# A change to a kernel

A Trainium2 kernel in raw Bass. Each change is traced through the code before it is run; then its result is given, and at the end why.

## The inputs

From the reference program:

~~~python
kernel_name = 'mk_vit_tower_d1_tok_img512_r4_a40001'
~~~

The reference program's inputs, by name, type and shape:

~~~text
x: float32 [16, 96, 96, 3]
L0_tok_conv_w: float32 [16, 16, 15, 128]
L0_tok_conv_b: float32 [128]
L0_tok_gamma: float32 [128]
L0_tok_beta: float32 [128]
L0_tok_dense_w: float32 [128, 128]
L0_tok_dense_b: float32 [128]
L0_attn_Wq: float32 [4, 128, 128]
L0_attn_Wk: float32 [4, 128, 128]
L0_attn_Wv: float32 [4, 128, 128]
L0_attn_rms_w: float32 [4, 8, 16]
L0_attn_Wo: float32 [4, 128, 128]
L0_attn_bo: float32 [4, 128]
L0_attn_diffw: float32 [4]
L0_attn_g_ffn: float32 [4, 128]
L0_attn_b_ffn: float32 [4, 128]
L0_attn_W1: float32 [4, 512, 128]
L0_attn_b1: float32 [4, 512]
L0_attn_W2: float32 [4, 128, 512]
L0_attn_b2: float32 [4, 128]
L0_attn_g_f: float32 [128]
L0_attn_b_f: float32 [128]
L0_ffn_switch_w: float32 [16, 128]
L0_ffn_switch_b: float32 [16]
L0_ffn_expert_w: float32 [16, 128, 128]
L0_ffn_expert_b: float32 [16, 128]
~~~

## The kernel

This version passes the check below. Parts that the changes do not touch are left out, as marked.

~~~python
from contextlib import ExitStack
import numpy as np
import concourse.bass as bass
from concourse import mybir
F32 = mybir.dt.float32
BF16 = mybir.dt.bfloat16
ALU = mybir.AluOpType
ACT = mybir.ActivationFunctionType
AX_X = mybir.AxisListType.X
IMGS, SIDE, CH, PATCH = 16, 96, 3, 16
GRID = SIDE // PATCH
SEQ = GRID * GRID
TOK = IMGS * SEQ
D = 128
LAYERS, HEADS, MLP, EXPERTS = 4, 8, 512, 16
EDIM = D // HEADS
FDIM = EDIM // 2
CAPACITY = int(1.2 * TOK / EXPERTS)
EPS_TOK, EPS_LN, EPS_RMS = 1e-3, 1e-5, 1.1920929e-07
PAIRS = IMGS // 2
HALF = TOK // 2
HPAIR = PAIRS // 2
CHUNK = 96
HCH = HALF // CHUNK
RCH = 2 * SEQ
HSUB = HEADS * 2 // 2
MC = MLP // D
WIN = PATCH + 2
RHO = 6
ROWG = WIN // RHO
KWIN = RHO * WIN
ROWPITCH = SIDE * CH + 48
TOKROWS = IMGS * GRID
C_IDENT, C_MEAN, C_SAMEIMG, C_SUMIMG = 0, 128, 256, 384
C_RMS, C_SUB, C_SELQ, C_CUM, C_ONE = 416, 418, 426, 462, 558
C_RANK, C_TOP, C_BOT, C_POW, C_END = 654, 670, 671, 672, 676
V_BO, V_G, V_B, V_B2, V_B1, V_RMS = 0, 4, 8, 12, 16, 32
V_CONVB, V_GAMMA, V_BETA, V_DENSEB, V_GF, V_BF, V_END = 40, 41, 42, 43, 44, 45, 46
L_BO, L_G, L_B, L_B2, L_B1, L_RMS, L_NDW, L_OMD, L_END = 0, 1, 2, 3, 4, 8, 12, 13, 14
def constants():
    c = np.zeros((128, C_END), np.float32)
# ... lines 42 to 59 left out
    def __init__(self, eng, sem):
        self.eng, self.sem, self.base, self.n = eng, sem, 0, 0
    def step(self, ins, meanwhile=None):
        self.n += 1
        ins.then_inc(self.sem, 1)
        if meanwhile:
            meanwhile()
        self.eng.wait_ge(self.sem, self.base + self.n)
    def rebase(self, base):
        self.base, self.n = base, 0
DVE_BEFORE, DVE_LAYER = 6, 18
def vit_tower(nc, x, conv_w, conv_b, gamma, beta, dense_w, dense_b, Wq, Wk, Wv, rms_w, Wo, bo, diffw,
              g_ffn, b_ffn, W1, b1, W2, b2, g_f, b_f, switch_w, switch_b, expert_w, expert_b, consts, out):
    ctx = ExitStack()
    with ctx:
        def sb(name, shape, dt=F32):
            return ctx.enter_context(nc.sbuf_tensor(name, shape, dt))
        def sem(name):
            return ctx.enter_context(nc.semaphore(name))
        ps = ctx.enter_context(nc.psum_tensor("ps", [128, 8, 512], F32))
# ... lines 80 to 89 left out
        params = sb("params", [128, LAYERS, L_END])
        lp = sb("lp", [128, L_END])
        lrms = sb("lrms", [128, 4])
        imgbuf = sb("imgbuf", [128, WIN * ROWPITCH])
# ... lines 94 to 100 left out
        X = sb("X", [128, TOK])
# ... lines 102 to 109 left out
        nqkvo = sb("nqkvo", [128, 4, 128])
        nW1 = sb("nW1", [128, MC, 128])
        nW2 = sb("nW2", [128, MC, 128])
        nWo2 = sb("nWo2", [128, 2, 4, 2, EDIM])
        tqkv = sb("tqkv", [128, 3, 128])
        tWo = sb("tWo", [128, 2, 2, 128])
        tW1 = sb("tW1", [128, MC, 128])
        tW2 = sb("tW2", [128, MC, 128])
        b1e = sb("b1e", [128, MC])
        qS = sb("qS", [128, 2, 2, HPAIR, SEQ])
        kSb = sb("kSb", [128, 2, 2, HPAIR, SEQ], BF16)
# ... lines 121 to 133 left out
        table = sb("table", [1, 1])
        gact = sb("gact", [128, 2, MC, HALF])
        swn = sb("swn", [EXPERTS, 128])
        swT = sb("swT", [128, EXPERTS])
# ... lines 138 to 141 left out
        NCH = TOK // CHUNK
# ... lines 143 to 153 left out
        names = """in_x0 in_x1 in_x2 in_top in_bot in_w0 in_w1 in_w2 in_w3 in_w4 in_c in_vec in_rms in_dense in_sw in_layer in_exp out_done
            halo_zero w_zero w_zero_p att_zero ximg_ok win_done xT_tr xT_cp weff_done conv_done dense_done
            cstb_done vec_tr vcol_done params_done lp_ready lrms_ready dvc
            ln_src ln_mean ln_cent ln_sq ln_stat ln_var ln_rs ln_rb h_done x_ready
            tr_qkv tr_wo tr_w1 tr_w2 wo_dup w_qkv w_o w_1 w_2 b1_ps b1_done
            qk_proj v_proj qk_ev v_ev q_sb k_sb qx_done qx_act kx_done sc_max sc_read nmax_done dmax_done scores_done exp_done pv_done
            o_done osq_done wo_ps rms_ps rms_ms rms_r rms_rb wo_sb ffn1 gelu_done ffn2
            sw_tr swT_done exp_tr exp_cp_a exp_cp_v lg_ps lg_done eg_done oh_done cum_ps route_done route_tr routeT_done
            mask_ps xm_done exp_ps rp_ps rp_sb y_done y_tr fin_a fin_v acopy""".split()
        S = {n: sem(n) for n in names}
        def half(t):
            return slice(HALF * t, HALF * t + HALF)
        def of_image(tokens, j):
            return tokens.rearrange("p (a j q) -> p a j q", j=2, q=SEQ)[:, :, j, :]
        def cols(bank, n, rows=slice(0, 128), at=0):
            return ps[rows, bank, at:at + n]
        SHIFTS = [(1, 1), (1, 0), (1, 2), (0, 1), (2, 1)]
        BANK_QKV = [(0, 1, 6), (4, 5, 7)]
        BANK_VALUE = [6, 7, 6, 7, 6, 6, 6, 1]
        BANK_NORM = [6, 7]
        BANK_POST = [7, 0]
        BANK_WO = [7, 1]
        BANK_UP = [2, 3, 4, 5, 1, 2, 3, 4]
        SPREAD_DVE = [6, 4]
        NTR = ROWG * CH * 2
        def load_shifted(eng, g, landed):
            du, dv = SHIFTS[g]
            for r in range(RHO):
                a0 = 1 if r < du else 0
                i0 = RHO * a0 + r - du
                n = (PATCH - 1 - i0) // RHO + 1
                dst = wshift[WIN * r + dv:WIN * r + dv + PATCH, g, a0:a0 + n, :]
                src = conv_w[i0::RHO, :, CH * g:CH * g + CH, :].rearrange("i j c d -> j i (c d)")
                eng.dma_start(dst, src).then_inc(landed, 16)
        block = ctx.enter_context(nc.Block())
        @block.sync
        def _(sp):
# ... lines 191 to 212 left out
            def load_layer(l):
                for n, w in enumerate((Wq, Wk, Wv, Wo)):
                    sp.dma_start(nqkvo[:, n, :], w[bass.ds(l, 1), :, :].rearrange("l a b -> (l a) b")).then_inc(S["in_layer"], 16)
                sp.dma_start(nW1[:, :, :], W1[bass.ds(l, 1), :, :].rearrange("l (m p) d -> p (l m) d", p=128)).then_inc(S["in_layer"], 16)
                sp.dma_start(nW2[:, :, :], W2[bass.ds(l, 1), :, :].rearrange("l p (m k) -> p (l m) k", m=MC)).then_inc(S["in_layer"], 16)
            load_layer(0)
            with sp.Fori(1, LAYERS) as l:
# ... lines 220 to 227 left out
        def _(pool):
# ... lines 229 to 244 left out
            def power(n, t):
                pool.wait_ge(S["ln_var"], 2 * n + t + 1)
                nc.gpsimd.tensor_tensor(rs[:, t, 0:HCH], ms[:, t, 0:HCH], cst[0:CHUNK, C_POW:C_POW + HCH],
                                        ALU.pow).then_inc(S["ln_rs"], 1)
# ... lines 249 to 252 left out
            def twice_wo(l):
                pool.wait_ge(S["in_layer"], 96 * l + 96)
                ones_of_heads = cst[:, C_ONE:C_ONE + EDIM].rearrange("p (h e) -> p h e", h=1).broadcast_to([128, HEADS, EDIM])
                for j in range(2):
                    cols_of_heads = nqkvo[:, 3, :].rearrange("p (h e) -> p h e", e=EDIM)
                    nc.gpsimd.tensor_tensor(nWo2[:, :, :, j, :].rearrange("p s c e -> p (s c) e"),
                                            cols_of_heads, ones_of_heads, ALU.mult).then_inc(S["wo_dup"], 1)
            def layer(l, last=False):
                def diagonal(p):
                    pool.wait_ge(S["nmax_done"], PAIRS * l + p + 1)
                    if p >= 2:
                        pool.wait_ge(S["scores_done"], PAIRS * l + p - 1)
                    nc.gpsimd.tensor_tensor(dmax[:, p % 2, :, :], selq_b.rearrange("p (a q) -> p a q", a=1).broadcast_to([128, 2 * HSUB, SEQ]),
                                            nmax[:, p % 2, :].rearrange("p (a q) -> p a q", q=1).broadcast_to([128, 2 * HSUB, SEQ]),
                                            ALU.mult).then_inc(S["dmax_done"], 1)
                def inverse_rms(t):
                    pool.wait_ge(S["rms_ms"], 2 * l + t + 1)
                    nc.gpsimd.tensor_tensor(rs[0:RCH, t, 0:4], ms[0:RCH, t, 0:4], cst[0:RCH, C_POW:C_POW + 4],
                                            ALU.pow).then_inc(S["rms_r"], 1)
# ... lines 272 to 281 left out
            with pool.Fori(0, LAYERS - 1) as l:
                layer(l)
            layer(LAYERS - 1, last=True)
            for n in (LAYERS + 2, LAYERS + 3):
                for t in range(2):
                    power(n, t)
        @block.scalar
        def _(act):
# ... lines 290 to 301 left out
            def square(n, t):
                act.wait_ge(S["ln_cent"], 2 * n + t + 1)
                nc.scalar.activation(sq[:, half(t)], xc[:, half(t)], ACT.Square).then_inc(S["ln_sq"], 1)
# ... lines 305 to 308 left out
            def copy_wqkv(l):
                act.wait_ge(S["tr_qkv"], l + 1)
                nc.scalar.copy(tqkv[:, :, :], cols(4, 384)).then_inc(S["w_qkv"], 1)
            def spread_act(l, t):
                act.wait_ge(S["q_sb"], 2 * l + t + 1)
                pr = slice(HPAIR * t, HPAIR * t + HPAIR)
                for a in range(SPREAD_DVE[t], HSUB):
                    ins = nc.scalar.activation(qx[:, pr, :, a, :].rearrange("p a u q -> p u a q"), qS[:, t, :, :, :],
                                               ACT.Copy, scale=cst[:, C_SUB + a:C_SUB + a + 1])
                ins.then_inc(S["qx_act"], 1)
# ... lines 319 to 333 left out
            def copy_v(l, t):
                bv = BANK_QKV[t][2]
                act.wait_ge(S["v_proj"], 2 * l + t + 1)
                pr = slice(HPAIR * t, HPAIR * t + HPAIR)
                for j in range(2):
                    r = slice(64 * j, 64 * j + SEQ)
                    ins = nc.scalar.copy(vd[r, pr, :, j, :], cols(bv, 512, r).rearrange("p (a h e) -> p a h e", a=HPAIR, h=HEADS))
                ins.then_inc(S["v_ev"], 1)
            def layer(l, last=False):
                act.wait_ge(S["tr_w1"], l + 1)
                nc.scalar.copy(tW1[:, :, :], cols(2, 512)).then_inc(S["w_1"], 1)
                act.wait_ge(S["tr_w2"], l + 1)
                nc.scalar.copy(tW2[:, :, :], cols(3, 512)).then_inc(S["w_2"], 1)
                copy_v(l, 0)
                copy_qk(l, 1)
                def exps(p):
                    b = 2 + 2 * (p % 2)
                    act.wait_ge(S["scores_done"], PAIRS * l + p + 1)
                    if p >= 2:
                        act.wait_ge(S["pv_done"], PAIRS * l + p - 1)
                    nc.scalar.activation(pT[:, p % 2, :, :], ps[:, b:b + 2, 0:HALF], ACT.Exp,
                                         scale=float(FDIM) ** -0.5).then_inc(S["exp_done"], 1)
                def square_heads(p):
                    act.wait_ge(S["o_done"], PAIRS * l + p + 1)
                    nc.scalar.activation(osq[:, :, p, :], o[:, :, p, :], ACT.Square).then_inc(S["osq_done"], 1)
                def copy_out(t):
                    act.wait_ge(S["wo_ps"], 2 * l + t + 1)
                    nc.scalar.activation(ao[:, t, :], cols(BANK_WO[t], HALF), ACT.Copy, scale=lp[:, L_OMD:L_OMD + 1]).then_inc(S["wo_sb"], 1)
                def gelu(t, m):
                    act.wait_ge(S["ffn1"], 2 * MC * l + MC * t + m + 1)
                    nc.scalar.activation(gact[:, t, m, :], cols(BANK_UP[MC * t + m], HALF), ACT.Gelu,
                                         bias=b1e[:, m:m + 1]).then_inc(S["gelu_done"], 1)
                exps(0)
# ... lines 367 to 391 left out
                gelu(0, 3)
                for m in range(MC):
                    gelu(1, m)
                if not last:
# ... lines 396 to 400 left out
            with act.Fori(0, LAYERS - 1) as l:
                layer(l)
            layer(LAYERS - 1, last=True)
            for t in range(2):
                square(LAYERS + 2, t)
# ... lines 406 to 419 left out
        def _(dve):
# ... lines 421 to 451 left out
            def center(n, t, src, bank=BANK_NORM):
                dve.wait_ge(S["ln_mean"], 2 * n + t + 1)
                nc.vector.tensor_tensor(xc[:, half(t)], src[:, half(t)], cols(bank[t], HALF), ALU.subtract).then_inc(S["ln_cent"], 1)
            def variance(n, t, eps, bank=BANK_NORM):
                dve.wait_ge(S["ln_stat"], 2 * n + t + 1)
                nc.vector.tensor_scalar(ms[:, t, 0:HCH], cols(bank[t], HCH, slice(0, CHUNK), 300), eps, None, ALU.add).then_inc(S["ln_var"], 1)
            def token_norm(t):
                dve.wait_ge(S["ln_rb"], t + 1)
                chain.step(nc.vector.scalar_tensor_tensor(hn[:, half(t)], xc[:, half(t)], vcol[:, V_GAMMA:V_GAMMA + 1],
                                                          cols(6 + t, HALF), ALU.mult, ALU.mult))
                nc.vector.tensor_scalar(hn[:, half(t)], hn[:, half(t)], vcol[:, V_BETA:V_BETA + 1], None, ALU.add).then_inc(S["h_done"], 1)
            def conv_bias(t):
                dve.wait_ge(S["conv_done"], t + 1)
                nc.vector.tensor_scalar(X1[:, half(t)], cols(6 + t, HALF), vcol[:, V_CONVB:V_CONVB + 1], None, ALU.add).then_inc(S["ln_src"], 1)
            def dense_bias(t):
                dve.wait_ge(S["dense_done"], t + 1)
                nc.vector.tensor_scalar(H0[:, half(t)], cols(t, HALF), vcol[:, V_DENSEB:V_DENSEB + 1], None, ALU.add).then_inc(S["ln_src"], 1)
            def scale_only(t):
                dve.wait_ge(S["ln_rb"], 2 + t + 1)
                nc.vector.tensor_tensor(X[:, half(t)], xc[:, half(t)], cols(6 + t, HALF), ALU.mult).then_inc(S["x_ready"], 1)
# ... lines 472 to 486 left out
            nc.vector.tensor_copy(params[:, :, 0:4].rearrange("p l k -> p k l"), vcol[:, 0:16].rearrange("p (k l) -> p k l", k=4))
            nc.vector.tensor_copy(params[:, :, L_B1:L_B1 + MC], vcol[:, V_B1:V_B1 + 16].rearrange("p (l m) -> p l m", l=LAYERS))
            for s in range(2):
                for j in range(2):
# ... lines 491 to 500 left out
            def spread(l, t, queries, keys):
                pr = slice(HPAIR * t, HPAIR * t + HPAIR)
                for buf, src, done, end in ((qx, qS, queries, SPREAD_DVE[t]), (kxb, kSb, keys, HSUB)):
                    for a in done:
                        ins = nc.vector.tensor_scalar(buf[:, pr, :, a, :].rearrange("p a u q -> p u a q"), src[:, t, :, :, :],
                                                      cst[:, C_SUB + a:C_SUB + a + 1], None, ALU.mult)
                        if a == end - 1:
                            ins.then_inc(S["qx_done" if buf is qx else "kx_done"], 1)
            def keys_bf16(l, t):
                dve.wait_ge(S["qk_proj"], 2 * l + t + 1)
                nc.vector.tensor_copy(kSb[:, t, :, :, :], cols(BANK_QKV[t][1], HALF).rearrange("p (u a q) -> p u a q", u=2, q=SEQ)).then_inc(S["k_sb"], 1)
                dve.wait_ge(S["k_sb"], 2 * l + t + 1)
            def rms_weights(l):
                nc.vector.tensor_copy(lrms[:, :], params[:, bass.ds(l, 1), L_RMS:L_RMS + 4].rearrange("p l k -> p (l k)")).then_inc(S["lrms_ready"], 1)
            def scaled_wo(l):
                dve.wait_ge(S["lrms_ready"], l + 1)
                dve.wait_ge(S["tr_wo"], l + 1)
                for s in range(2):
                    for j in range(2):
                        k = 2 * s + j
                        ins = nc.vector.tensor_scalar(tWo[:, s, j, :], cols(5, 128, at=128 * s), lrms[:, k:k + 1], None, ALU.mult)
                ins.then_inc(S["w_o"], 1)
            def layer(l, last=False):
                chain.rebase(DVE_LAYER * l + DVE_BEFORE)
                dve.wait_ge(S["x_ready"], 2 * l + 2)
                nc.vector.tensor_copy(lp[:, :], params[:, bass.ds(l, 1), :].rearrange("p l k -> p (l k)")).then_inc(S["lp_ready"], 1)
                def maxima(p):
                    dve.wait_ge(S["sc_max"], PAIRS * l + p + 1)
                    if p >= 2:
                        dve.wait_ge(S["dmax_done"], PAIRS * l + p - 1)
                    nc.vector.tensor_reduce(nmax[:, p % 2, :], ps[:, 0:2, 0:HALF].rearrange("p u (a k) -> p u a k", k=SEQ),
                                            AX_X, ALU.max, negate=True).then_inc(S["nmax_done"], 1)
                def normalize(p, meanwhile=None):
                    b = BANK_VALUE[p]
                    dve.wait_ge(S["pv_done"], PAIRS * l + p + 1)
                    sums = cols(b, 144, at=144).rearrange("p (s i q) -> p s i q", s=2, i=2)
                    vals = cols(b, 144).rearrange("p (s i q) -> p s i q", s=2, i=2)
                    r, w = rden[:, p % 2], on[:, p % 2]
                    chain.step(nc.vector.reciprocal(r, sums), meanwhile)
                    chain.step(nc.vector.tensor_tensor(w, vals, r, ALU.mult))
                    nc.vector.scalar_tensor_tensor(o[:, :, p, :], w[:, :, 1, :], lp[:, L_NDW:L_NDW + 1], w[:, :, 0, :],
                                                   ALU.mult, ALU.add).then_inc(S["o_done"], 1)
                def mean_square(t):
                    dve.wait_ge(S["rms_ps"], 2 * l + t + 1)
                    nc.vector.tensor_scalar(ms[0:RCH, t, :], cols(BANK_POST[t], 4, slice(0, RCH), 300), EPS_RMS, None, ALU.add).then_inc(S["rms_ms"], 1)
                def add_attention(t):
                    dve.wait_ge(S["wo_sb"], 2 * l + t + 1)
                    dve.wait_ge(S["rms_rb"], 2 * l + t + 1)
                    chain.step(nc.vector.tensor_tensor(xa[:, t, :], ao[:, t, :], cols(BANK_POST[t], HALF), ALU.mult))
                    nc.vector.scalar_tensor_tensor(X1[:, half(t)], xa[:, t, :], lp[:, L_BO:L_BO + 1], X[:, half(t)],
                                                   ALU.add, ALU.add).then_inc(S["ln_src"], 1)
                def scale_norm(t):
                    dve.wait_ge(S["ln_rb"], 2 * l + 4 + t + 1)
                    nc.vector.scalar_tensor_tensor(hn[:, half(t)], xc[:, half(t)], lp[:, L_G:L_G + 1], cols(BANK_POST[t], HALF),
                                                   ALU.mult, ALU.mult).then_inc(S["h_done"], 1)
                dve.wait_ge(S["q_sb"], 2 * l + 1)
# ... lines 557 to 578 left out
                normalize(7, lambda: variance(l + 2, 0, EPS_LN, BANK_POST))
                dve.wait_ge(S["b1_ps"], l + 1)
                nc.vector.tensor_tensor(b1e[:, :], lp[:, L_B1:L_B1 + MC], cols(5, MC), ALU.add).then_inc(S["b1_done"], 1)
                mean_square(1)
                scale_norm(0)
# ... lines 584 to 589 left out
                def add_mlp(t):
                    dve.wait_ge(S["ffn2"], 2 * l + t + 1)
                    nc.vector.scalar_tensor_tensor(X[:, half(t)], cols(6 + t, HALF), lp[:, L_B2:L_B2 + 1], X1[:, half(t)],
                                                   ALU.add, ALU.add).then_inc(S["x_ready"], 1)
                add_mlp(0)
# ... lines 595 to 604 left out
            with dve.Fori(0, LAYERS - 1) as l:
                layer(l)
            layer(LAYERS - 1, last=True)
            chain.rebase(DVE_LAYER * LAYERS + DVE_BEFORE)
            n = LAYERS + 2
# ... lines 610 to 632 left out
            def over(v):
                return v.rearrange("p (c e) -> p c e", e=1).broadcast_to([CHUNK, NCH, EXPERTS])
# ... lines 635 to 667 left out
            dve.wait_ge(S["rp_sb"], 1)
            dve.wait_ge(S["exp_ps"], EXPERTS + 1)
            for t in range(2):
                chain.step(nc.vector.tensor_tensor(hn[:, half(t)], rpb[:, half(t)], cols(6 + t, HALF), ALU.mult))
                nc.vector.tensor_tensor(hn[:, half(t)], hn[:, half(t)], X1[:, half(t)], ALU.add).then_inc(S["y_done"], 1)
            dve.wait_ge(S["y_tr"], 2)
            nc.vector.tensor_copy(fin[:, HCH:NCH, :], cols(3, HCH * 128, slice(0, CHUNK))).then_inc(S["fin_v"], 1)
        @block.tensor
        def _(pe):
            mm = nc.tensor.matmul
            def turn(dst, src, k):
                return nc.tensor.transpose(dst, src, ident[0:k, 0:k])
            pe.wait_ge(S["in_c"], 16)
            for g in range(NTR):
                pe.wait_ge(S["win_done"], g // 2 + 1)
                if g >= 6:
                    pe.wait_ge(S["xT_cp"], g - 5)
                for w in range(3):
                    ins = turn(cols(g % 6, TOKROWS, slice(0, KWIN), TOKROWS * w), xwin[:, 3 * g + w, :], TOKROWS)
                ins.then_inc(S["xT_tr"], 1)
            pe.wait_ge(S["xT_cp"], NTR)
            def conv(t, chunks):
                for k in chunks:
                    pe.wait_ge(S["weff_done"], k // CH + 1)
                    ins = mm(cols(6 + t, HALF), wshift[:, 0, k // CH, D * (k % CH):D * (k % CH) + D],
                             xT[:, k, :, 48 * t:48 * t + 48].rearrange("p w n -> p n w"), start=(k == 0), stop=(k == ROWG * CH - 1))
                if k == ROWG * CH - 1:
                    ins.then_inc(S["conv_done"], 1)
            def mean(n, t, src, ready, value, bank=BANK_NORM):
                pe.wait_ge(ready, value)
                mm(cols(bank[t], HALF), meanw, src[:, half(t)], start=True, stop=True).then_inc(S["ln_mean"], 1)
            def stat(n, t, bank=BANK_NORM):
                pe.wait_ge(S["ln_sq"], 2 * n + t + 1)
                for c in range(HCH):
                    ins = mm(cols(bank[t], 1, slice(0, CHUNK), 300 + c), sq[:, HALF * t + CHUNK * c:HALF * t + CHUNK * c + CHUNK],
                             meanw[:, 0:1], start=True, stop=True)
                ins.then_inc(S["ln_stat"], 1)
            def bcast(n, t, bank=BANK_NORM):
                pe.wait_ge(S["ln_rs"], 2 * n + t + 1)
                for c in range(HCH):
                    ins = mm(cols(bank[t], CHUNK, at=CHUNK * c), rs[:, t, c:c + 1].broadcast_to([CHUNK, 128]), ident[0:CHUNK, 0:CHUNK],
                             start=True, stop=True)
                ins.then_inc(S["ln_rb"], 1)
            def norm(n, src, ready, value):
                for t in range(2):
                    mean(n, t, src, ready, value + t)
                for t in range(2):
                    stat(n, t)
                for t in range(2):
                    bcast(n, t)
            def dense(t):
                pe.wait_ge(S["h_done"], t + 1)
                mm(cols(t, HALF), densew[:, :], hn[:, half(t)], start=True, stop=True).then_inc(S["dense_done"], 1)
            conv(0, range(0, 6))
            pe.wait_ge(S["in_vec"], 16 * 11)
            pe.wait_ge(S["in_rms"], 48)
            turn(cols(5, V_END), vrow[:, :], V_END).then_inc(S["vec_tr"], 1)
            conv(0, range(6, 9))
            conv(1, range(0, 3))
            mean(0, 0, X1, S["ln_src"], 1)
            conv(1, range(3, 6))
            stat(0, 0)
            conv(1, range(6, 9))
            bcast(0, 0)
            mean(0, 1, X1, S["ln_src"], 2)
            pe.wait_ge(S["in_dense"], 16)
            dense(0)
            stat(0, 1)
            mean(1, 0, H0, S["ln_src"], 3)
            bcast(0, 1)
            stat(1, 0)
            dense(1)
            bcast(1, 0)
            mean(1, 1, H0, S["ln_src"], 4)
            stat(1, 1)
            bcast(1, 1)
            pe.wait_ge(S["att_zero"], 3)
            pe.wait_ge(S["cstb_done"], 1)
            def turn_qkv(l):
                pe.wait_ge(S["in_layer"], 96 * l + 96)
                for n in range(3):
                    ins = turn(cols(4, 128, at=128 * n), nqkvo[:, n, :], 128)
                ins.then_inc(S["tr_qkv"], 1)
            def turn_wo(l):
                pe.wait_ge(S["wo_dup"], 2 * l + 2)
                for s in range(2):
                    ins = turn(cols(5, 128, at=128 * s), nWo2[:, s, :, :, :].rearrange("p c j e -> p (c j e)"), 128)
                ins.then_inc(S["tr_wo"], 1)
            def project(l, t):
                bq, bk, bv = BANK_QKV[t]
                pe.wait_ge(S["x_ready"], 2 * l + t + 1)
                pe.wait_ge(S["w_qkv"], l + 1)
                if t == 0 and not isinstance(l, int):
                    pe.wait_ge(S["gelu_done"], 2 * MC * l - MC + 1)
                if t == 1:
                    pe.wait_ge(S["w_o"], l + 1)
                for b, n in ((bq, 0), (bk, 1)):
                    for u in range(2):
                        for j in range(2):
                            ins = mm(cols(b, HALF // 2, slice(64 * j, 64 * j + 64), HALF // 2 * u), tqkv[:, n, 64 * u:64 * u + 64],
                                     of_image(X[:, half(t)], j), start=True, stop=True)
                ins.then_inc(S["qk_proj"], 1)
                for a in range(HPAIR):
                    for j in range(2):
                        at = HALF * t + 2 * SEQ * a + SEQ * j
                        ins = mm(cols(bv, 128, slice(64 * j, 64 * j + SEQ), 128 * a), X[:, at:at + SEQ], tqkv[:, 2, :], start=True, stop=True)
                ins.then_inc(S["v_proj"], 1)
            def layer(l, last=False):
                for m in range(MC):
                    ins = turn(cols(2, 128, at=128 * m), nW1[:, m, :], 128)
                ins.then_inc(S["tr_w1"], 1)
                for m in range(MC):
                    ins = turn(cols(3, 128, at=128 * m), nW2[:, m, :], 128)
                ins.then_inc(S["tr_w2"], 1)
                project(l, 1)
                def approx(p):
                    t = p // HPAIR
                    pe.wait_ge(S["qk_ev"], 2 * l + t + 1)
                    pe.wait_ge(S["kx_done"], 2 * l + t + 1)
                    if p >= 1:
                        pe.wait_ge(S["nmax_done"], PAIRS * l + p)
                    for u in range(2):
                        ins = mm(cols(u, HALF), qdb[:, p, u, :, :].rearrange("p j q -> p (j q)"), kxb[:, p, u, :, :], start=True, stop=True)
                    ins.then_inc(S["sc_max"], 1)
                def scores(p):
                    b = 2 + 2 * (p % 2)
                    pe.wait_ge(S["qx_done"], 2 * l + p // HPAIR + 1)
                    pe.wait_ge(S["qx_act"], 2 * l + p // HPAIR + 1)
                    if p == 0:
                        pe.wait_ge(S["w_1"], l + 1)
                        pe.wait_ge(S["w_2"], l + 1)
                    if p == 1:
                        pe.wait_ge(S["qk_ev"], 2 * l + 2)
                    if p >= 2:
                        pe.wait_ge(S["exp_done"], PAIRS * l + p - 1)
                    for u in range(2):
                        mm(cols(b + u, HALF), kd[:, p, u, :, :].rearrange("p j q -> p (j q)"), qx[:, p, u, :, :], start=True, stop=False)
                def less_max(p):
                    b = 2 + 2 * (p % 2)
                    pe.wait_ge(S["dmax_done"], PAIRS * l + p + 1)
                    for u in range(2):
                        ins = mm(cols(b + u, HALF), sameimg_b, dmax[:, p % 2, HSUB * u:HSUB * u + HSUB, :], start=False, stop=True)
                    ins.then_inc(S["scores_done"], 1)
                def values(p):
                    b = BANK_VALUE[p]
                    pe.wait_ge(S["exp_done"], PAIRS * l + p + 1)
                    if p < 2:
                        pe.wait_ge(S["v_ev"], 2 * l + p + 1)
                    same_bank = [q for q in range(p) if BANK_VALUE[q] == b]
                    if same_bank:
                        pe.wait_ge(S["o_done"], PAIRS * l + same_bank[-1] + 1)
                    for h in range(HEADS):
                        u, c = h // 4, h % 4
                        w = pT[:, p % 2, u, 2 * SEQ * c:2 * SEQ * c + 2 * SEQ]
                        r = slice(32 * c, 32 * c + 32)
                        mm(cols(b, 2 * SEQ, r, 2 * SEQ * u), vd[:, p, h, :, :].rearrange("p j e -> p (j e)"), w, start=True, stop=True)
                        ins = mm(cols(b, 2 * SEQ, r, 144 + 2 * SEQ * u), cst[:, C_SUMIMG:C_SUMIMG + 32], w, start=True, stop=True)
                    ins.then_inc(S["pv_done"], 1)
                def mean_squares(t):
                    pe.wait_ge(S["osq_done"], PAIRS * l + HPAIR * t + HPAIR)
                    for c in range(2):
                        for s in range(2):
                            a = HPAIR * t + 2 * c
                            ins = mm(cols(BANK_POST[t], 2, slice(0, RCH), 300 + 2 * c), osq[:, s, a:a + 2, :].rearrange("p a q -> p (a q)"),
                                     cst[:, C_RMS:C_RMS + 2], start=(s == 0), stop=(s == 1))
                    ins.then_inc(S["rms_ps"], 1)
                def rms_bcast(t):
                    pe.wait_ge(S["rms_r"], 2 * l + t + 1)
                    if t == 0:
                        pe.wait_ge(S["wo_sb"], 2 * l + 1)
                    for j in range(2):
                        for c in range(2):
                            ins = mm(of_image(cols(BANK_POST[t], HALF), j)[:, 2 * c:2 * c + 2, :], rs[0:RCH, t, 2 * c + j:2 * c + j + 1].broadcast_to([RCH, 128]),
                                     ident[0:RCH, 0:RCH], start=True, stop=True)
                    ins.then_inc(S["rms_rb"], 1)
                def project_out(t):
                    pe.wait_ge(S["o_done"], PAIRS * l + HPAIR * t + HPAIR)
                    if t == 0:
                        pe.wait_ge(S["rms_ms"], 2 * l + 1)
                    for j in range(2):
                        for s in range(2):
                            ins = mm(of_image(cols(BANK_WO[t], HALF), j), tWo[:, s, j, :],
                                     o[:, s, HPAIR * t:HPAIR * t + HPAIR, :].rearrange("p a q -> p (a q)"), start=(s == 0), stop=(s == 1))
                    ins.then_inc(S["wo_ps"], 1)
                def up(t, m):
                    pe.wait_ge(S["h_done"], 2 * l + 2 + t + 1)
                    if t == 1 and m >= 1:
                        pe.wait_ge(S["gelu_done"], 2 * MC * l + m)
                    if t == 0 and m == 3:
                        pe.wait_ge(S["b1_done"], l + 1)
                    if not last and t == 0 and m == 2:
                        pe.wait_ge(S["w_qkv"], l + 2)
                    mm(cols(BANK_UP[MC * t + m], HALF), tW1[:, m, :], hn[:, half(t)], start=True, stop=True).then_inc(S["ffn1"], 1)
                def down(t, m):
                    if m == 0:
                        pe.wait_ge(S["o_done"], PAIRS * l + PAIRS)
                    pe.wait_ge(S["gelu_done"], 2 * MC * l + MC * t + m + 1)
                    ins = mm(cols(6 + t, HALF), tW2[:, m, :], gact[:, t, m, :], start=(m == 0), stop=(m == MC - 1))
                    if m == MC - 1:
                        ins.then_inc(S["ffn2"], 1)
                approx(0)
                scores(0)
                approx(1)
                scores(1)
                less_max(0)
                approx(2)
                values(0)
                less_max(1)
                for p in range(2, 5):
                    scores(p)
                    approx(p + 1)
                    values(p - 1)
                    less_max(p)
                scores(5)
                approx(6)
                values(4)
                less_max(5)
                scores(6)
                mean_squares(0)
                approx(7)
                project_out(0)
                values(5)
                less_max(6)
                rms_bcast(0)
                scores(7)
                values(6)
                less_max(7)
                mean(l + 2, 0, X1, S["ln_src"], 2 * l + 5, BANK_POST)
                values(7)
                stat(l + 2, 0, BANK_POST)
                if not last:
                    turn_qkv(l + 1)
                pe.wait_ge(S["lp_ready"], l + 1)
                for m in range(MC):
                    ins = mm(cols(5, 1, at=m), tW1[:, m, :], lp[:, L_B:L_B + 1], start=True, stop=True)
                ins.then_inc(S["b1_ps"], 1)
                bcast(l + 2, 0, BANK_POST)
                mean_squares(1)
                project_out(1)
                rms_bcast(1)
                for m in range(MC):
                    up(0, m)
                mean(l + 2, 1, X1, S["ln_src"], 2 * l + 6, BANK_POST)
                down(0, 0)
                stat(l + 2, 1, BANK_POST)
                down(0, 1)
                down(0, 2)
                bcast(l + 2, 1, BANK_POST)
                down(0, 3)
                if not last:
                    turn_wo(l + 1)
                for m in range(MC):
                    up(1, m)
                if not last:
                    project(l + 1, 0)
                for m in range(MC):
                    down(1, m)
            turn_qkv(0)
            turn_wo(0)
            project(0, 0)
            with pe.Fori(0, LAYERS - 1) as l:
                layer(l)
            layer(LAYERS - 1, last=True)
            pe.wait_ge(S["in_exp"], 16)
            pe.wait_ge(S["in_sw"], 48)
            n = LAYERS + 2
            for t in range(2):
                mean(n, t, X, S["x_ready"], 2 * LAYERS + t + 1)
            turn(cols(0, EXPERTS), swn[:, :], EXPERTS).then_inc(S["sw_tr"], 1)
            for t in range(2):
                stat(n, t)
            for g in range(2):
                for k in range(4):
                    ins = turn(cols(2 + g, 128, at=128 * k), nexp[:, 4 * g + k, :], 128)
                ins.then_inc(S["exp_tr"], 1)
            for t in range(2):
                bcast(n, t)
            for g in range(2, 4):
                for k in range(4):
                    ins = turn(cols(2 + g, 128, at=128 * k), nexp[:, 4 * g + k, :], 128)
                ins.then_inc(S["exp_tr"], 1)
            norm(LAYERS + 3, X1, S["ln_src"], 2 * LAYERS + 5)
            pe.wait_ge(S["swT_done"], 1)
            for c in range(NCH):
                if c % HCH == 0:
                    pe.wait_ge(S["x_ready"], 2 * LAYERS + 2 + c // HCH + 1)
                ins = mm(cols(0, EXPERTS, slice(0, CHUNK), EXPERTS * c), X[:, CHUNK * c:CHUNK * c + CHUNK], swT[:, :], start=True, stop=True)
            ins.then_inc(S["lg_ps"], 1)
            pe.wait_ge(S["oh_done"], 1)
            for c in range(NCH):
                dst = cols(1, EXPERTS, slice(0, CHUNK), EXPERTS * c)
                for k in range(c):
                    mm(dst, cstb[0:CHUNK, C_ONE:C_ONE + CHUNK], ohb[:, k, :], start=(k == 0), stop=False)
                ins = mm(dst, cstb[0:CHUNK, C_CUM:C_CUM + CHUNK], ohb[:, c, :], start=(c == 0), stop=True)
            ins.then_inc(S["cum_ps"], 1)
            pe.wait_ge(S["route_done"], 1)
            pe.wait_ge(S["exp_cp_a"], 2)
            pe.wait_ge(S["exp_cp_v"], 2)
            for c in range(NCH):
                ins = turn(cols(2 + c // HCH, CHUNK, slice(0, EXPERTS + 2), CHUNK * (c % HCH)), route[:, c, :], CHUNK)
            ins.then_inc(S["route_tr"], 1)
            pe.wait_ge(S["routeT_done"], 1)
            def mask(e):
                b = 2 + 2 * (e % 2)
                if e >= 2:
                    pe.wait_ge(S["xm_done"], e - 1)
                for t in range(2):
                    ins = mm(cols(b + t, HALF), identb[0:EXPERTS + 2, e:e + 1].broadcast_to([EXPERTS + 2, 128]), routeTb[:, half(t)],
                             start=True, stop=True)
                ins.then_inc(S["mask_ps"], 1)
            mask(0)
            mask(1)
            for t in range(2):
                mm(cols(t, HALF), ident[0:EXPERTS + 2, EXPERTS + 1:EXPERTS + 2].broadcast_to([EXPERTS + 2, 128]), routeT[:, half(t)],
                   start=True, stop=True).then_inc(S["rp_ps"], 1) if t == 1 else mm(
                       cols(t, HALF), ident[0:EXPERTS + 2, EXPERTS + 1:EXPERTS + 2].broadcast_to([EXPERTS + 2, 128]), routeT[:, half(t)],
                       start=True, stop=True)
            for t in range(2):
                mm(cols(6 + t, HALF), ebn[:, :], routeT[0:EXPERTS, half(t)], start=True, stop=False)
            for e in range(EXPERTS + 1):
                pe.wait_ge(S["xm_done"], e + 1)
                for t in range(2):
                    ins = mm(cols(6 + t, HALF), texp[:, e, :] if e < EXPERTS else ident, xm[:, e % 3, half(t)],
                             start=False, stop=(e == EXPERTS))
                ins.then_inc(S["exp_ps"], 1)
                if e + 2 <= EXPERTS:
                    mask(e + 2)
            for t in range(2):
                pe.wait_ge(S["y_done"], t + 1)
                for c in range(HCH):
                    ins = turn(cols(2 + t, 128, slice(0, CHUNK), 128 * c), hn[:, HALF * t + CHUNK * c:HALF * t + CHUNK * c + CHUNK], 128)
                ins.then_inc(S["y_tr"], 1)
_ORDER = ['x', 'L0_tok_conv_w', 'L0_tok_conv_b', 'L0_tok_gamma', 'L0_tok_beta', 'L0_tok_dense_w', 'L0_tok_dense_b',
          'L0_attn_Wq', 'L0_attn_Wk', 'L0_attn_Wv', 'L0_attn_rms_w', 'L0_attn_Wo', 'L0_attn_bo', 'L0_attn_diffw',
          'L0_attn_g_ffn', 'L0_attn_b_ffn', 'L0_attn_W1', 'L0_attn_b1', 'L0_attn_W2', 'L0_attn_b2', 'L0_attn_g_f',
          'L0_attn_b_f', 'L0_ffn_switch_w', 'L0_ffn_switch_b', 'L0_ffn_expert_w', 'L0_ffn_expert_b']
def kernel(**inputs):
    import concourse.bacc as bacc
    from concourse.bass_utils import run_bass_kernel_spmd
    nc = bacc.Bacc("TRN2", target_bir_lowering=False, num_devices=1)
    arrays, args = {}, []
    for name in _ORDER + ['consts']:
        a = constants() if name == 'consts' else np.ascontiguousarray(inputs[name])
        arrays[f"in_{name}_dram"] = a
        args.append(nc.dram_tensor(f"in_{name}_dram", a.shape, mybir.dt.from_np(a.dtype), kind="ExternalInput").ap())
    args.append(nc.dram_tensor("out_0_dram", (IMGS, SEQ, D), F32, kind="ExternalOutput").ap())
    vit_tower(nc, *args)
    r = run_bass_kernel_spmd(nc, [arrays], core_ids=[0])
    return r.results[0]["out_0_dram"]
~~~

## The check

Each version is built for the chip and then run in the instruction-level simulator with its race detector on. The run must end, and the outputs must be finite and agree with the reference within bounds. A version can fail by a data race, a semaphore race, a deadlock, NaN or inf, wrong values, a read of memory that it has not written, or a refusal by the build. The simulator fills memory that was never written with NaN and refuses most reads of bytes that still belong to an earlier tile.

## Change 1, to the kernel above

~~~diff
--- before.py
+++ after.py
@@ -865,15 +865,16 @@
                     ins = mm(cols(6 + t, HALF), tW2[:, m, :], gact[:, t, m, :], start=(m == 0), stop=(m == MC - 1))
                     if m == MC - 1:
                         ins.then_inc(S["ffn2"], 1)
+                def mlp_bias():
+                    pe.wait_ge(S["lp_ready"], l + 1)
+                    for m in range(MC):
+                        ins = mm(cols(5, 1, at=m), tW1[:, m, :], lp[:, L_B:L_B + 1], start=True, stop=True)
+                    ins.then_inc(S["b1_ps"], 1)
                 approx(0)
                 scores(0)
                 approx(1)
-                scores(1)
                 less_max(0)
-                approx(2)
-                values(0)
-                less_max(1)
-                for p in range(2, 5):
+                for p in range(1, 5):
                     scores(p)
                     approx(p + 1)
                     values(p - 1)
@@ -897,16 +898,15 @@
                 stat(l + 2, 0, BANK_POST)
                 if not last:
                     turn_qkv(l + 1)
-                pe.wait_ge(S["lp_ready"], l + 1)
-                for m in range(MC):
-                    ins = mm(cols(5, 1, at=m), tW1[:, m, :], lp[:, L_B:L_B + 1], start=True, stop=True)
-                ins.then_inc(S["b1_ps"], 1)
                 bcast(l + 2, 0, BANK_POST)
                 mean_squares(1)
                 project_out(1)
+                up(0, 0)
+                up(0, 1)
                 rms_bcast(1)
-                for m in range(MC):
-                    up(0, m)
+                up(0, 2)
+                up(0, 3)
+                mlp_bias()
                 mean(l + 2, 1, X1, S["ln_src"], 2 * l + 6, BANK_POST)
                 down(0, 0)
                 stat(l + 2, 1, BANK_POST)
~~~

### Trace

1. The hunks, in diff order.
   - A new helper `mlp_bias()` holds the `lp_ready` wait, four N=1 matmuls into bank 5 (reading `tW1` and `lp`), and the `b1_ps` increment.
   - The attention opening drops its hand-written `scores(1)`, `approx(2)`, `values(0)`, `less_max(1)`. The loop becomes `range(1, 5)`. This touches banks 0 to 6, `sc_max`, `scores_done`, `pv_done`.
   - The bias matmuls are removed from their place between `turn_qkv(l + 1)` and `bcast(l + 2, 0, BANK_POST)`.
   - `up(0, 0)` and `up(0, 1)` (banks 2, 3) move ahead of `rms_bcast(1)`. `up(0, 2)` and `up(0, 3)` (banks 4, 5) follow it, and `mlp_bias()` comes last, before `mean(l + 2, 1, ...)`.

2. Attention opening, the first trips. The old PE order is approx0, scores0, approx1, scores1, less_max0, approx2, values0, less_max1, scores2. The new one is approx0, scores0, approx1, less_max0, and for p=1 scores1, approx2, values0, less_max1; p=2 then gives scores2, approx3, values1, less_max2. The last trip p=4 gives scores4, approx5, values3, less_max4. Each call still occurs once, and only `scores(1)` and `less_max(0)` swap. Does `less_max(0)` now wait on something `scores(1)` supplied? It waits `dmax_done >= 8l + 1`. Pool's `diagonal(0)` gives that after `nmax_done >= 8l + 1`, and DVE's `maxima(0)` gives that after `sc_max >= 8l + 1`, which comes from `approx(0)`. Moreover `approx(1)` already waits `nmax_done >= 8l + 1`. `scores(1)` is not in the chain.

3. Banks in that swap. `scores(0)` opens groups in banks 2 and 3 with start=True, and `less_max(0)` closes them with start=False; nothing starts a group in banks 2 or 3 between them. `scores(1)` opens banks 4 and 5 and is preceded by its `qk_ev >= 2l + 2` wait. Bank 5's `tWo` copy by DVE is covered by the `w_o` wait in `project(l, 1)`, issued earlier on PE, and bank 4's weight copy by the `w_qkv` wait there. `exps(0)` may now read banks 2 and 3 while `scores(1)` writes 4 and 5, which are different banks. The semaphore totals are unchanged. The body of `copy_qk` is left out, but it signals `qk_ev` through lines that did not change, and ACT issues `copy_qk(l, 1)` before `exps(0)` either way.

4. The removed bias block. The wait that went with it is `lp_ready >= l + 1`, now inside `mlp_bias()`. DVE issues `lp_ready` at the head of its layer, long before. Does anything between the old place and the new one need `b1_ps`? The consumer on DVE is:
   - `normalize(7, ...)`
   - `dve.wait_ge(S["b1_ps"], l + 1)`
   - the `b1e` add, which increments `b1_done`
   - `mean_square(1)`
   - `scale_norm(0)`
   
   DVE therefore sits at the `b1_ps` wait before it can run `mean_square(1)` or `scale_norm(0)`. This needs following on the PE side.

5. PE in layer l=0, from `values(7)` on. `stat(2, 0)` waits `ln_sq`. `turn_qkv(1)` waits `in_layer >= 192`, and the next weights come from the sync loop, partly left out. `bcast(2, 0)` waits `ln_rs >= 5`. That needs `ln_var` number 5, which DVE's `variance(2, 0, ...)` increments as the `meanwhile` of `normalize(7)`, before the `b1_ps` wait. `mean_squares(1)` waits `osq_done >= 8`, and `project_out(1)` waits `o_done >= 8`; both derive from `normalize(7)`, again before that wait. PE thus can get as far as `up(0, 0)`.

6. `up(0, 0)` in layer 0: `pe.wait_ge(S["h_done"], 2 * l + 2 + t + 1)` asks for 3. `token_norm(0)` and `token_norm(1)` give 2, and layer 0's first increment is in `scale_norm(0)`. That call lies after DVE's wait for `b1_ps >= 1`. The only increment of `b1_ps` is in `mlp_bias()`, which PE issues after `up(0, 0)`, `up(0, 1)`, `rms_bcast(1)`, `up(0, 2)`, `up(0, 3)`. PE waits on `h_done` 3, DVE waits on `b1_ps` 1, and neither can move.

7. Could another increment break the cycle? `h_done` might be raised in the left-out DVE lines 557 to 578, before `normalize(7)`. The printed helpers that raise it are `token_norm` and `scale_norm`. `scale_norm(0)` is printed after the `b1_ps` wait, and `scale_norm(1)` needs `ln_rb` from `bcast(l + 2, 1)`, which PE issues later still. An extra increment would also shift the count that `2 * l + 2 + t + 1` relies on. The cycle stands on that ground. It also stands independently through `up(0, 3)`, below.

8. A second cycle: `if t == 0 and m == 3: pe.wait_ge(S["b1_done"], l + 1)`. In layer 0 PE asks for `b1_done >= 1`. DVE raises it only after `b1_ps >= 1`, which `mlp_bias()`, the very next PE call, supplies. Even if `up(0, 0)` were let through, PE would block here for ever. That wait guarded bank 5: the bias columns had to be read into `b1e` before `up(0, 3)` overwrote them.

9. A third cycle lies between these. `rms_bcast(1)` waits `rms_r >= 2`, from `inverse_rms(1)` on Pool, which needs `rms_ms >= 2` from DVE's `mean_square(1)`, and that is also behind the `b1_ps` wait.

10. Does the early `up` pair make a race before the stop? `up(0, 0)` and `up(0, 1)` write banks 2 and 3, last read by `exps(6)`. `values(6)` waited `exp_done >= 7` earlier on PE, so the order is held. In bank 5, `scores(7)` was read by `exps(7)`, and `values(7)` waited `exp_done >= 8`. Nothing unordered appears ahead of the block.

11. The builder. The new matmuls have the same operands as the old, fp32 SBUF into PSUM. `mlp_bias` is defined before use and closes over `l`. No new memory is allocated. No refusal is in sight.

12. Weighing. The attention reordering is harmless. The first fault met is in layer 0 at `up(0, 0)`, where PE waits for `h_done` 3 while DVE waits for `b1_ps` 1. It is certain on every schedule, with two more cycles behind it. The forecast is that the run stops with PE and DVE waiting on each other.

Verdict before the run: it deadlocks (chance of passing: 1 in 100).

### Result

The version deadlocked.

~~~text
DeadlockException: Deadlock detected!
simulate(): machine quiescent with 32 timeline(s) still parked — deadlock:
  Core 0: PE waits for DVE, DVE waits for PE.
  The program has branches, so an instruction said to be still to come may never run.
  Core 0: PE is stuck at I-1771 (Matmult, kernel.py:860): h_done (Sem144) is 2 and must be >= 3. DVE I-904 (TensorScalarPt
~~~

## Trying a fix

Step 6 names this fault: PE's Matmult I-1771 is `up(0, 0)` in layer 0, with `h_done` at 2 and 3 wanted. The message is cut after DVE's I-904, likely the `b1e` add. The late `mlp_bias()` must precede `up(0, 0)`.

~~~diff
--- before.py
+++ after.py
@@ -902,4 +902,5 @@
                 mean_squares(1)
                 project_out(1)
+                mlp_bias()
                 up(0, 0)
                 up(0, 1)
@@ -907,5 +908,4 @@
                 up(0, 2)
                 up(0, 3)
-                mlp_bias()
                 mean(l + 2, 1, X1, S["ln_src"], 2 * l + 6, BANK_POST)
                 down(0, 0)
~~~

`b1_ps` now comes before the PE waits of the three cycles: `h_done` in `up(0, 0)`, `rms_r` in `rms_bcast(1)` and `b1_done` in `up(0, 3)`. The PE calls ahead of it need only what DVE supplies before its `b1_ps` wait. Bank 5 is free, since `values(7)` waited for `exp_done` 8, and `up(0, 3)` still waits for the read. Counts stay equal. The left-out ACT and DVE order is the remaining risk, and it looks small. Chance of passing: 93 in 100.

The patched version passed the check.

The run confirms that the layer-0 deadlock is gone and that results agree in the simulator; the patched version was not run on a chip. The patch cures the fault and keeps the helper, the folded loop and the split `up` calls, giving up only the late place of `mlp_bias()`. "likely the `b1e` add" does not fit: that add is a `tensor_tensor`, while I-904 is `TensorScalarPt`, which fits the `scalar_tensor_tensor` of `scale_norm(0)` better. The forecast leaves a risk on left-out ACT and DVE lines.

## Why change 1 failed

The rule comes from the code: no engine may wait in program order for an increment that another engine raises only after a later increment from the first. Before the change, the bias block stood ahead of `bcast(l + 2, 0, BANK_POST)`, so `b1_ps` rose before PE waited on anything that DVE issues behind it. The Trainium skill's page "Debugging Trainium Hangs" lists an unsatisfiable set of semaphore waits as a cause of hangs, so a chip would hang too (not run).

The trace in hindsight. The forecast of the trace was right, and step 6 decided it.

Step 1 is false in "banks 0 to 6": the loop `range(1, 5)` also issues `values(1)` and `values(3)`, and `BANK_VALUE` puts both in bank 7. Nothing rested on it.

Step 8 is false in "PE would block here for ever" if only `up(0, 0)` were let through: `rms_bcast(1)` stands ahead of `up(0, 3)`, and by step 9 PE would stop there first. The cycle that step 8 describes is real, and the forecast did not rest on that sentence.

Step 7 leaned partly on left-out DVE lines for `h_done`; the reported value settles that doubt. Step 5 rested partly on unseen sync, ACT and DVE lines, and PE reaching the `h_done` wait bears out that it could get there. The failing run never reached the cycles of steps 8 and 9. The patched version has neither, since `mlp_bias()` now comes before `up(0, 0)`, and so before `rms_bcast(1)` and `up(0, 3)`.

To carry over. When a block that raises a semaphore moves later on one engine, find the wait for it on the other engine, list what that engine issues after the wait, and check that none of the calls the block now follows needs any of it.
